# A change to a kernel

A Trainium2 kernel in raw Bass. Each change is traced through the code before it is run; then its result is given, and at the end why.

## The inputs

From the reference program:

~~~python
kernel_name = 'mk_perceiver_d1_seqx_r2_9c17eb'
~~~

The reference program's inputs, by name, type and shape:

~~~text
x: float32 [4, 128, 512]
ctx_1024: float32 [4, 2048, 512]
fside_1x1xSxS2_0: float32 [1, 1, 128, 2048]
L0_xattn_Wq: float32 [512, 512]
L0_xattn_Wk: float32 [512, 512]
L0_xattn_Wv: float32 [512, 512]
L0_xattn_Wo: float32 [512, 512]
L0_attn_lower_bound: float32 [512]
L0_attn_attn_norm_w: float32 [512]
L0_attn_w_i: float32 [512, 512]
L0_attn_w_f: float32 [512, 512]
L0_attn_w_g: float32 [512, 512]
L0_attn_g_norm_w: float32 [512]
L0_attn_w_o: float32 [512, 512]
L0_attn_mlp_norm_w: float32 [512]
L0_attn_w_gate: float32 [2816, 512]
L0_attn_w_down: float32 [512, 1408]
L0_ffn_Wr: float32 [512, 8]
L0_ffn_br: float32 [8]
L0_ffn_W1: float32 [8, 512, 2048]
L0_ffn_b1: float32 [8, 2048]
L0_ffn_W2: float32 [8, 2048, 512]
L0_ffn_b2: float32 [8, 512]
~~~

## The kernel

This version passes the check below. Parts that the changes do not touch are left out, as marked.

~~~python
from contextlib import ExitStack
import concourse.bass as bass
from concourse import mybir
F32 = mybir.dt.float32
F32R = mybir.dt.float32r
BF16 = mybir.dt.bfloat16
I32 = mybir.dt.int32
U32 = mybir.dt.uint32
ALU = mybir.AluOpType
ACT = mybir.ActivationFunctionType
AX = mybir.AxisListType
P = 128
B = 4
D = 512
DT = D // P
KEYS = 2048
HEADS = 16
DH = D // HEADS
QUAD = P // DH
CHUNK = 512
KTILES = KEYS // P
INNER = 1408
IT = INNER // P
CHUNKS = KEYS // CHUNK
BANK = 512
EXPERTS = 8
HID = 2048
HT = HID // P
STACKS = 3
PARTS = 3
SLOTS = 192
ROUNDS = -(-B * P // SLOTS)
ROUND_MAGIC = 1.5 * 2.0 ** 23
LOWEST = -3.0e38
MATS = ("i", "f", "g", "o", "gate", "down")
COLS = {"i": DT * D, "f": DT * D, "g": DT * D, "o": DT * D, "gate": DT * 2 * INNER, "down": IT * D}
FIRST = {mat: sum(COLS[m] for m in MATS[:i]) for i, mat in enumerate(MATS)}
TERN_COLS = sum(COLS.values())
GROUPS = ((0, 1), (2, 3))
class Signal:
    def __init__(self, sem):
        self.sem = sem
        self.count = 0
class Queue:
    def __init__(self, done):
        self.done = done
        self.steps = []
        self.waited = {}
        self.branch = self.join = None
    def wait(self, *marks):
        for mark in marks:
            if mark is None:
                continue
            if isinstance(mark, list):
                self.wait(*mark)
                continue
            signal, count = mark
            if self.waited.get(id(signal), 0) < count:
                self.waited[id(signal)] = count
                self.steps.append((None, (signal, count), None, None, 0))
    def quiet(self, method, *args, **named):
        self.steps.append((method, args, named, None, 0))
    def op(self, method, *args, **named):
        self.steps.append((method, args, named, self.done, 1))
        self.done.count += 1
        return (self.done, self.done.count)
    def dma(self, signal, method, *args, **named):
        self.steps.append((method, args, named, signal, 16))
        signal.count += 16
        return (signal, signal.count)
    def last(self):
        return (self.done, self.done.count) if self.done.count else None
    def emit(self, engine, steps):
        for method, args, named, signal, by in steps:
            if method is None:
                engine.wait_ge(args[0].sem, args[1])
                continue
            made = method(*args, **named)
            if signal is not None:
                made.then_inc(signal.sem, by)
    def replay(self, engine, load):
        self.emit(engine, self.steps[:self.branch])
        with engine.register("fullest") as fullest:
            engine.reg_load(fullest, load)
            with engine.If_cmp(fullest, SLOTS, "IS_GT"):
                self.emit(engine, self.steps[self.branch:self.join])
        self.emit(engine, self.steps[self.join:])
def perceiver_block(nc, a, out, debug=None):
    with ExitStack() as life:
        def sb(name, shape, dt, stack=life):
            return stack.enter_context(nc.sbuf_tensor(name, shape, dt))
        def signal(name):
            return Signal(life.enter_context(nc.semaphore(name)))
        pe, dve, act, pool, sp = nc.tensor, nc.vector, nc.scalar, nc.gpsimd, nc.sync
        T = Queue(signal("tensor_done"))
        V = Queue(signal("vector_done"))
        A = Queue(signal("scalar_done"))
        G = Queue(signal("gpsimd_done"))
        S = Queue(signal("sync_done"))
        psum = life.enter_context(nc.psum_tensor("psum", [P, 8, BANK], F32))
        ident = sb("ident", [P, P], F32)
        identb = sb("identb", [P, P], BF16)
        region_bias = ExitStack()
        biasmap = sb("biasmap", [P, KEYS], F32, region_bias)
        region_bias.close()
# ... lines 106 to 111 left out
        wsum = sb("wsum", [P, 4], F32)
        wmean = sb("wmean", [P, 2, len(MATS)], F32)
        col = sb("col", [P, 48, B], F32)
        names = {}
        def scalars(name):
            names.setdefault(name, len(names))
            assert len(names) <= 48
            return col[:, names[name], :]
        def cols(column, group):
            return column[:, group[0]:group[-1] + 1]
# ... lines 122 to 131 left out
        def rsqrt_cols(dst, src, scale, eps, after):
            G.wait(after, constants)
            m = G.op(pool.tensor_scalar, dst, src, scale, eps, ALU.mult, ALU.add)
            G.wait(m)
            return G.op(pool.tensor_tensor, dst, dst, minus_half[:, 0:dst.shape[1]], ALU.pow)
        def layernorm(dst, src, key, after):
            rstd = scalars(key)
            ready = []
            for group in GROUPS:
                for b in group:
# ... lines 142 to 144 left out
                    m = V.op(dve.bn_aggr, meanvar[:, b, :], stats[:, b, :])
                ready.append(rsqrt_cols(cols(rstd, group), meanvar[:, group[0]:group[-1] + 1, 1], 1.0, 1e-5, m))
            marks = []
            for group, m in zip(GROUPS, ready):
                V.wait(m)
                marks += [V.op(dve.tensor_scalar, dst[:, b, :], src[:, b, :], meanvar[:, b, 0:1], rstd[:, b:b + 1],
                               ALU.subtract, ALU.mult) for b in group]
            return marks
        def transpose_tile(dst, src, bank, after, bank_free, copier):
            T.wait(after, bank_free, constants)
            for k in range(DT):
                m = T.op(pe.transpose, psum[:, bank, k * P:(k + 1) * P], src[:, k * P:(k + 1) * P], ident[:, :])
            copied = psum[:, bank, :].rearrange("p (k t) -> p k t", k=DT)
            copier.wait(m)
            if copier is A:
                return A.op(act.copy, dst, copied)
            return V.op(dve.tensor_copy, dst, copied)
        region_kv, region_f, region_r = ExitStack(), ExitStack(), ExitStack()
        kT = sb("kT", [P, DT, KEYS], F32, region_kv)
        v = sb("v", [P, KTILES, D], F32, region_kv)
        region_kv.close()
        WSLOTS = 4
# ... lines 167 to 172 left out
        wv_lo = sb("wv_lo", [P, DT, D], F32R, region_r)
        region_c = ExitStack()
        ctx_raw = sb("ctx_raw", [P, DT, CHUNK], F32, region_c)
        ctx_part = sb("ctx_part", [P, 2, 2, DT, CHUNK], F32R, region_c)
# ... lines 177 to 180 left out
        PS = 2 * QUAD
        region_p = ExitStack()
        early_stack = sb("early_stack", [P, PS, KEYS], F32R, region_p)
        region_p.close()
# ... lines 185 to 187 left out
        PTS = 3
# ... lines 189 to 196 left out
        q_parts = nc.dram_tensor("q_parts", (2, D, B * P), F32, kind="Internal").ap()
        ternary_dram = nc.dram_tensor("ternary_weights", (P, TERN_COLS), BF16, kind="Internal").ap()
        attended = nc.dram_tensor("attended", (D, B * P), F32, kind="Internal").ap()
# ... lines 200 to 203 left out
        def load_ctx(b, c, free):
            S.wait(free)
            return S.dma(s_ctx, sp.dma_start, ctx_raw[:, :, :],
                         a["ctx_t"][b].rearrange("(k p) n -> p k n", p=P)[:, :, c * CHUNK:(c + 1) * CHUNK])
# ... lines 208 to 211 left out
        bias_loaded = S.dma(s_bias, sp.dma_start, biasmap[:, :], a["bias"])
        def split(hi, lo, raw, after):
            V.wait(after)
            m = V.op(dve.tensor_copy, hi, raw)
            V.wait(m)
            return V.op(dve.tensor_tensor, lo, raw, hi.bitcast(F32), ALU.subtract)
        wk_split = split(wk_hi[:, :, :], wk_lo[:, :, :], wk_sb, wk_loaded)
        WORK = (4, 5, 6)
        OUT_BANK = 7
        work_free = {w: None for w in WORK}
        turn = [0]
        def next_bank():
            w = WORK[turn[0] % len(WORK)]
            turn[0] += 1
            return w
# ... lines 227 to 231 left out
        def project_keys(c, half, ready, tiles=range(DT)):
            for m in tiles:
                w = next_bank()
                T.wait(work_free[w], ready, wk_split)
                for k in range(DT):
                    wh, wl = wk_hi[:, k, m * P:(m + 1) * P], wk_lo[:, k, m * P:(m + 1) * P]
                    T.quiet(pe.matmul, psum[:, w, :], wh, ctx_part[:, half, 0, k, :], start=(k == 0), stop=False)
                    T.quiet(pe.matmul, psum[:, w, :], wh, ctx_part[:, half, 1, k, :], start=False, stop=False)
                    done = T.op(pe.matmul, psum[:, w, :], wl, ctx_part[:, half, 0, k, :], start=False, stop=(k == DT - 1))
                A.wait(done, kT_read[m])
                kT_ready[m, c] = work_free[w] = A.op(act.copy, kT[:, m, c * CHUNK:(c + 1) * CHUNK], psum[:, w, :])
                step()
        def project_values(c, half, tiles=range(CHUNK // P)):
            for t in tiles:
# ... lines 246 to 252 left out
                if c < CHUNKS - 1:
                    V.wait(done, v_read[kt])
                    v_ready[kt] = work_free[w] = V.op(dve.tensor_copy, v[:, kt, :], psum[:, w, :])
                    step()
                else:
                    A.wait(done, v_read[kt])
                    v_ready[kt] = work_free[w] = A.op(act.copy, v[:, kt, :], psum[:, w, :])
# ... lines 260 to 270 left out
        def load_queries(n, b, g):
            S.wait(q_stored, queries_read[n % 2])
            for block, part in enumerate((0, 0, 1)):
                queries_loaded[n % 2] = S.dma(
                    s_queries[n % 2], sp.dma_start,
                    qstack[block * DH:(block + 1) * DH, n % 2, :, :].bitcast(F32),
                    q_parts[part, g * P:(g + 1) * P, b * P:(b + 1) * P].rearrange("(j d) t -> d j t", d=DH))
        def split_keys(g, free):
            V.wait(free, keys_moved, [kT_ready[g, c] for c in range(CHUNKS)])
            high = V.op(dve.tensor_copy, keys_hi[:, :], kT[:, g, :])
            G.wait(free, keys_moved, high)
            low = G.op(pool.tensor_tensor, keys_lo[:, :], kT[:, g, :], keys_hi[:, :].bitcast(F32), ALU.subtract)
            kT_read[g] = low
            keys_moved.clear()
            return high, low
        def stack_of(g, j):
            return STACKS + j if g == 0 else (QUAD * (g - 1) + j) % STACKS
        def stack_place(n, g, j):
            return early_stack[:, (QUAD * (n + 1) + j) % PS, :] if g == 0 else stack[:, stack_of(g, j), :]
        def load_stack(n, g, j, split_done, free=None):
            i = stack_of(g, j)
            high, low = split_done
            place = stack_place(n, g, j)
            S.wait(slot_free[(QUAD * (n + 1) + j) % PS] if g == 0 else [stack_read[i], free])
            for block, part, ready in ((0, keys_hi, high), (2, keys_hi, high), (1, keys_lo, low)):
                S.wait(ready)
                stack_loaded[i] = S.dma(s_stack[i], sp.dma_start,
                                        place[block * DH:(block + 1) * DH, :].bitcast(F32),
                                        part[j * DH:(j + 1) * DH, :].bitcast(F32))
            keys_moved.append(stack_loaded[i])
        def scores(n, g, j):
            h, slot, i = QUAD * g + j, (QUAD * n + j) % PS, stack_of(g, j)
# ... lines 303 to 314 left out
            def add_bias(half, lowest):
                keys = slice(half * 2 * CHUNK, (half + 1) * 2 * CHUNK)
                V.wait(done[half])
                s_free[half] = V.op(
                    dve.tensor_tensor_reduce, prob[:, slot, keys],
                    psum[:, 2 * half:2 * half + 2, :].rearrange("p a n -> p (a n)"), biasmap[:, keys], 1.0,
                    lowest, ALU.add, ALU.max, top[:, h, half:half + 1])
                return s_free[half]
            first = add_bias(0, LOWEST)
            def second_half():
                V.wait(first)
                V.wait(add_bias(1, top[:, h, 0:1]))
                return V.op(dve.tensor_scalar, top[:, h, 2:3], top[:, h, 1:2], -1.0, None, ALU.mult)
            return second_half
        def exponentials(n, g, j, negated):
            h, slot = QUAD * g + j, (QUAD * n + j) % PS
            A.wait(negated, sums_read.get(h))
            m = A.op(act.activation, prob[:, slot, :], prob[:, slot, :], ACT.Exp, bias=top[:, h, 2:3], scale=1.0,
                     accum_out=top[:, h, 3:4])
            return slot, m
        probT_read = [None] * PTS
        sums_read = {}
        def weighted_values(n, b, g, heads, quarter=None, meanwhile=None, exponentiate=None):
            half = n % 2
            outp = psum[:, OUT_BANK, half * P:(half + 1) * P]
            def turn_tile(kt):
# ... lines 341 to 345 left out
                if kt == KTILES - 1:
                    for slot, _ in heads:
                        slot_free[slot] = done
                q = V if kt in STARTS else A
                q.wait(done, probT_read[r])
                if q is A:
# ... lines 352 to 355 left out
            def multiply(kt):
                r = kt % PTS
                T.wait(moved[kt], v_ready[kt], out_read if kt == 0 else None)
                for j in range(QUAD):
                    cols = slice((QUAD * g + j) * DH, (QUAD * g + j + 1) * DH)
                    done = T.op(pe.matmul, outp[j * DH:(j + 1) * DH, :], v[:, kt, cols],
                                probT[:, r, j * P:(j + 1) * P], start=(kt == 0), stop=(kt == KTILES - 1),
                                tile_position=(0, j * DH))
                v_read[kt] = probT_read[r] = done
                return done
            result = None
            def spread_reciprocals():
                V.wait(heads[-1][1], rinv_read[half])
                m = V.op(dve.reciprocal, rinv[:, half, :], top[:, QUAD * g:QUAD * (g + 1), 3])
                for h in range(QUAD * g, QUAD * (g + 1)):
                    sums_read[h] = m
                V.wait(m, rbc_read[0])
                m = V.op(dve.tensor_copy, rbc[:, :].rearrange("p (j d) -> p j d", j=QUAD),
                         rinv[:, half, :].rearrange("p (j d) -> p j d", d=1).broadcast_to([P, QUAD, DH]))
                rinv_read[half] = m
                spread_ready[0] = m
            def turn_reciprocals():
                w = next_bank()
                T.wait(spread_ready[0], work_free[w])
                m = rbc_read[0] = T.op(pe.transpose, psum[:, w, 0:P], rbc[:, :], ident[:, :])
                A.wait(m, rT_read[0])
                rT_ready[0] = work_free[w] = A.op(act.copy, rT[:, :], psum[:, w, 0:P])
            def finish(direct=None):
                multiply(KTILES - 2)
                product = multiply(KTILES - 1)
                V.wait(rT_ready[0], product, attended_stored[half])
                dst = oT[:, half, :] if direct is None else direct
                m = rT_read[0] = out_read[half] = V.op(dve.tensor_tensor, dst, outp, rT[:, :], ALU.mult)
                if direct is not None:
                    return
                S.wait(m)
                attended_stored[half] = S.dma(s_attended[half], sp.dma_start,
                                              attended[g * P:(g + 1) * P, b * P:(b + 1) * P], oT[:, half, :])
# ... lines 394 to 413 left out
        def finish_quad(direct=None):
            if unfinished:
                unfinished.pop()(direct)
        STARTS = (0, 3, 7, 11, KTILES)
# ... lines 418 to 423 left out
        def ternary_steps(mats, size):
# ... lines 425 to 428 left out
            mark = {}
            def load():
                S.wait(slot_free)
                for mat in mats:
                    source = rows(a[weights_raw[mat]])
                    at = (first[mat] + 1) * size
                    mark["raw"] = S.dma(s_raw, sp.dma_start,
                                        prob_flat[:, at:at + COLS[mat]].rearrange("p (k n) -> p k n",
                                                                                  n=source.shape[2]), source)
            def add_up(mat, part, parts):
                width = COLS[mat] // parts
                at = (first[mat] + 1) * size + part * width
                V.wait(mark["raw"])
                column = mats.index(mat) * parts + part
                mark["sum"] = V.op(dve.tensor_reduce, wsum[:, column:column + 1], prob_flat[:, at:at + width], AX.X,
                                   ALU.add, apply_absolute_value=True)
# ... lines 445 to 458 left out
            def round_piece(p):
                mat = pieces[p][0]
                i = MATS.index(mat)
                A.wait(mark["mean"])
                m = A.op(act.activation, raw(p), raw(p), ACT.Identity, bias=magic[:, 0:1], scale=wmean[:, 1, i:i + 1])
                V.wait(m)
                mark[p] = V.op(dve.tensor_scalar, raw(p), raw(p), ROUND_MAGIC - 1.0, ROUND_MAGIC + 1.0, ALU.max,
                               ALU.min)
            def finish_piece(p):
                A.wait(mark[p], A.last())
                mark["made"] = A.op(act.activation, result(p), raw(p), ACT.Identity, bias=magic[:, 1:2], scale=1.0)
            def store():
                nonlocal slot_free, ternary_stored
                n = len(pieces)
                S.wait(mark["made"])
                ternary_stored = S.dma(
                    s_ternary, sp.dma_start,
                    ternary_dram[:, FIRST[mats[0]]:FIRST[mats[0]] + n * size].rearrange("p (n s) -> p n s", n=n),
                    prob_flat[:, 0:n * size].rearrange("p (n s) -> p n s", n=n).bitcast(BF16)[:, :, 0:size])
                slot_free = [[ternary_stored, V.last(), A.last()]] * PS
# ... lines 479 to 484 left out
                def both(p=p):
                    if p < len(pieces):
                        round_piece(p)
                    if p:
                        finish_piece(p - 1)
# ... lines 490 to 492 left out
        WINDOWS = {1: (("i", "f", "g", "o"), DT * D), 2: (("gate",), INNER), 3: (("down",), INNER)}
        steps = []
        def step():
            if steps:
                steps.pop(0)()
        def split_chunk(number):
            nonlocal ctx_loaded
            half = number % 2
            V.wait(ctx_read[half])
            ready = split(ctx_part[:, half, 0, :, :], ctx_part[:, half, 1, :, :], ctx_raw[:, :, :], ctx_loaded)
            if (number + 1) % CHUNKS:
                ctx_loaded = load_ctx(number // CHUNKS, (number + 1) % CHUNKS, ready)
            return ready
# ... lines 506 to 601 left out
        for b in range(B):
            w = next_bank()
            T.wait(work_free[w], wo_loaded, attended_loaded, out_read if b == B - 1 else None)
            for g in range(DT):
                done = T.op(pe.matmul, psum[:, w, :], attended_sb[:, g, b * P:(b + 1) * P], wo_sb[:, g, :],
                            start=(g == 0), stop=(g == DT - 1))
            V.wait(done, x_loaded)
            m = work_free[w] = V.op(dve.tensor_tensor, x1[:, b, :], psum[:, w, :], x_again[:, b, :], ALU.add)
            x1_ready.append(m)
        attention_over = [q.last() for q in (T, V, A, G)]
        region_2 = ExitStack()
        sb("place_of_ternary", [P, TERN_COLS], BF16, region_2)
        tern = {mat: ternary[:, FIRST[mat]:FIRST[mat] + COLS[mat]].rearrange(
            "p (k n) -> p k n", n=2 * INNER if mat == "gate" else D) for mat in MATS}
        z_int = sb("z_int", [P, B, INNER], BF16, region_2)
        z_intT = sb("z_intT", [P, IT, B * P], BF16, region_2)
# ... lines 618 to 640 left out
        def bank():
            bank_turn[0] += 1
            return bank_turn[0] % 8
        def squares(key, src, width, marks):
            ready = []
            for group in GROUPS:
                for b in group:
                    A.wait(marks[b], A.last())
                    m = A.op(act.activation, junk[:, 0:width], src(b), ACT.Square,
                             accum_out=scalars(key)[:, b:b + 1])
                m = rsqrt_cols(cols(scalars(key), group), cols(scalars(key), group), 1.0 / width, 1e-6, m)
                ready += [m] * len(group)
            return ready
        def quantize(key, src, dst, width, marks):
# ... lines 655 to 657 left out
            for b in range(B):
                V.wait(marks[b])
                peaks.append(V.op(dve.tensor_reduce, peak[:, b:b + 1], src(b), AX.X, ALU.max,
                                  apply_absolute_value=True))
            rounded, steps = [], []
            for group in GROUPS:
                part = lambda column: cols(column, group)
# ... lines 665 to 667 left out
                m = V.op(dve.tensor_scalar, part(quantum), part(peak), 1e-5, 1.0 / 127.0, ALU.max, ALU.mult)
                steps.append(m)
                V.wait(m)
                m = V.op(dve.reciprocal, part(factor), part(quantum))
# ... lines 672 to 677 left out
            for b in range(B):
                V.wait(rounded[b])
                out_marks.append(V.op(dve.tensor_scalar, dst(b), src(b), ROUND_MAGIC, 127.0, ALU.subtract, ALU.min))
            return out_marks, quantum, steps
        def turn_integers(dst, src, tiles, marks):
            done = []
            for b in range(B):
                copied = []
                for k0 in range(0, tiles, 4):
# ... lines 687 to 690 left out
                    for k in ks:
                        m = T.op(pe.transpose, half[:, (k - k0) * P:(k - k0 + 1) * P], src(b)[:, k * P:(k + 1) * P],
                                 identb[:, :])
                    q = V if (b + k0 // 4) % 2 else A
                    q.wait(m)
                    args = (dst[:, k0:ks[-1] + 1, b * P:(b + 1) * P],
                            half[:, 0:len(ks) * P].rearrange("p (k t) -> p k t", t=P))
                    m = bank_free[w] = (V.op(dve.tensor_copy, *args) if q is V else A.op(act.copy, *args))
                    copied.append(m)
                done.append(copied)
            return done
        def token_scale(i, quantum, mat, after):
            V.wait(after)
            k = MATS.index(mat)
            return V.op(dve.tensor_scalar, tok[:, i, :], quantum, wmean[:, 0, k:k + 1], None, ALU.mult)
        tern_ready = {n: tern_loaded for n in MATS}
        resid_ready = layernorm(resid, x1, "rstd1", x1_ready)
        def normalised(key, gain):
            rr, ready = squares(key, lambda b: resid[:, b, :], D, resid_ready), []
            for b in range(B):
                V.wait(rr[b], small)
                ready.append(V.op(dve.scalar_tensor_tensor, work[:, b, :], resid[:, b, :],
                                  scalars(key)[:, b:b + 1], gains[:, gain, :], ALU.mult, ALU.mult))
            return ready
        ready = normalised("rr", 0)
        ready, quantum, step = quantize("qa", lambda b: work[:, b, :], lambda b: q_int[:, b, :], D, ready)
        turned = turn_integers(q_intT, lambda b: q_int[:, b, :], DT, ready)
        w = bank()
        V.wait(step)
        m = V.op(dve.tensor_copy, spread[:, :, :],
                 quantum.rearrange("p (b t) -> p b t", t=1).broadcast_to([P, B, P]))
# ... lines 722 to 729 left out
        for c in range(DT):
# ... lines 731 to 751 left out
            m = V.op(dve.scalar_tensor_tensor, scan[:, 0, c, :], scan[:, 1, c, :], 1.0, scan[:, 0, c, :],
                     ALU.subtract, ALU.mult, reverse0=True)
            V.wait(m)
            for b in range(B):
                span = slice(b * P, (b + 1) * P)
                m = V.op(dve.tensor_tensor_scan, scan[:, 2, c, span], scan[:, 1, c, span], scan[:, 0, c, span], 0.0,
                         ALU.mult, ALU.add)
            state_ready.append(m)
        g_scaled = token_scale(0, quantum, "g", step)
        g_ready = {}
        for b in range(B):
# ... lines 763 to 781 left out
        for b in range(B):
# ... lines 783 to 785 left out
            V.wait(m)
            ready.append(V.op(dve.tensor_tensor, work[:, b, :], work[:, b, :], swish_g[:, b, :], ALU.mult))
        ready, quantum, step = quantize("qo", lambda b: work[:, b, :], lambda b: q_int[:, b, :], D, ready)
        turned = turn_integers(q_intT, lambda b: q_int[:, b, :], DT, ready)
        o_scaled = token_scale(1, quantum, "o", step)
        def ternary_product(mat, srcT, tiles, scaled, i, marks):
            out_marks = []
            for b in range(B):
# ... lines 794 to 799 left out
                m = bank_free[w] = V.op(dve.scalar_tensor_tensor, resid[:, b, :], psum[:, w, :], tok[:, i, b:b + 1],
                                        resid[:, b, :], ALU.mult, ALU.add)
                out_marks.append(m)
            return out_marks
        resid_ready = ternary_product("o", q_intT, DT, o_scaled, 1, turned)
        ready = normalised("rm", 2)
        ready, quantum, step = quantize("qm", lambda b: work[:, b, :], lambda b: q_int[:, b, :], D, ready)
        turned = turn_integers(q_intT, lambda b: q_int[:, b, :], DT, ready)
        gate_scaled = token_scale(2, quantum, "gate", step)
        raws_done = [V.last(), A.last()]
        z = scan[:, :, :, :].rearrange("p a c t -> p (a c t)")[:, 0:B * INNER].rearrange("p (b n) -> p b n", b=B)
        z_ready = []
        for b in range(B):
            for lo in range(0, INNER, BANK):
# ... lines 814 to 827 left out
                m = bank_free[w_up] = V.op(dve.scalar_tensor_tensor, dst, psum[:, w_up, 0:n_], tok[:, 2, b:b + 1],
                                           dst, ALU.mult, ALU.mult)
            z_ready.append(m)
        V.wait(raws_done)
        ready, quantum, step = quantize("qz", lambda b: z[:, b, :], lambda b: z_int[:, b, :], INNER, z_ready)
        turned = turn_integers(z_intT, lambda b: z_int[:, b, :], IT, ready)
        z_scaled = token_scale(3, quantum, "down", step)
        resid_ready = ternary_product("down", z_intT, IT, z_scaled, 3, turned)
        x2_ready = []
        for b in range(B):
            V.wait(resid_ready[b])
            x2_ready.append(V.op(dve.tensor_tensor, x1[:, b, :], x1[:, b, :], resid[:, b, :], ALU.add))
        region_2.close()
        x1_ready = x2_ready
        phase2_over = [q.last() for q in (T, V, A, G)]
        wslot += [sb(f"wslot{i}", [P, DT * HID], F32) for i in range(2, WSLOTS)]
        xm = sb("xm", [P, B, D], F32)
        xm_hi = sb("xm_hi", [P, B, D], F32R)
        xm_lo = sb("xm_lo", [P, B, D], F32R)
        route = ExitStack()
        xmT = sb("xmT", [P, DT, B * P], F32, route)
        route.close()
        hidden = sb("hidden", [P, HT, SLOTS], F32)
        wr = sb("wr", [P, DT, EXPERTS], F32)
        br = sb("br", [P, EXPERTS], F32)
        b1 = sb("b1", [P, EXPERTS, HT], F32)
        b2 = sb("b2", [EXPERTS, D], F32)
        iota_e = sb("iota_e", [P, EXPERTS], F32)
        iota_s = sb("iota_s", [P, SLOTS], F32)
        before = sb("before", [P, P], BF16)
        onesb = sb("onesb", [P, P], BF16)
        logits = sb("logits", [P, B, EXPERTS], F32)
        best = sb("best", [P, B, 8], F32)
        best_at = sb("best_at", [P, B, 8], U32)
        best_atf = sb("best_atf", [P, B, 2], F32)
        gates2 = sb("gates2", [P, B, 4], F32)
        onehot = sb("onehot", [P, B, 2, EXPERTS], F32)
        gate = sb("gate", [P, B, EXPERTS], F32)
        gateT = sb("gateT", [EXPERTS, B * P], F32)
        chosen = sb("chosen", [P, B, EXPERTS], F32)
        chosenb = sb("chosenb", [P, B, EXPERTS], BF16)
        place = sb("place", [P, B, EXPERTS], F32)
        load = sb("load", [P, 1], I32)
        pick = sb("pick", [P, 2, B, 2, SLOTS], F32R)
        picked = sb("picked", [P, 2, DT, SLOTS], F32)
        pickT = sb("pickT", [P, 2, B * P], F32R)
        slot_gate = sb("slot_gate", [P, 2, 2], F32)
        yT = sb("yT", [P, DT, SLOTS], F32)
        y_hi = sb("y_hi", [P, 2, D], F32R)
        y_lo = sb("y_lo", [P, 2, D], F32R)
        STILES = [(st, min(P, SLOTS - st * P)) for st in range(-(-SLOTS // P))]
        s_w = [signal(f"weights{i}_in") for i in range(WSLOTS)]
        w_free = [attention_over, attention_over, phase2_over, phase2_over]
        w_turn = [0]
        def load_weights(source):
            i = w_turn[0] % WSLOTS
            w_turn[0] += 1
            S.wait(w_free[i])
            return i, S.dma(s_w[i], sp.dma_start, wslot[i][:, :].rearrange("p (k n) -> p k n", n=source.shape[1]),
                            source.rearrange("(k p) n -> p k n", p=P))
        def expert_loads(e):
            return load_weights(a["w1"][e]), load_weights(a["w2"][e])
# ... lines 890 to 892 left out
        S.dma(s_route, sp.dma_start, wr[:, :, :], a["wr"].rearrange("(k p) e -> p k e", p=P))
        S.dma(s_route, sp.dma_start, br[:, :], a["br"].rearrange("(o e) -> o e", o=1).broadcast_to([P, EXPERTS]))
        S.dma(s_route, sp.dma_start, b1[:, :, :], a["b1_t"])
        route_loaded = S.dma(s_route, sp.dma_start, b2[:, :], a["b2"])
# ... lines 897 to 899 left out
        V.wait(phase2_over)
        G.op(pool.iota, iota_e[:, :], [[1, EXPERTS]], base=0, channel_multiplier=0,
             allow_small_or_imprecise_dtypes=True)
        G.op(pool.iota, iota_s[:, :], [[1, SLOTS]], base=1, channel_multiplier=0,
             allow_small_or_imprecise_dtypes=True)
        m = G.op(pool.memset, onesb[:, :], 1.0)
# ... lines 906 to 908 left out
        OUT = range(4)
        RING = (4, 5, 6, 7)
        bank_free = {w: phase2_over for w in range(8)}
        ring_turn = [0]
        def ring():
            ring_turn[0] += 1
            return RING[ring_turn[0] % len(RING)]
        normed = layernorm(xm, x1, "rstd2", x2_ready)
        for b in range(B):
            w = ring()
            m = bank_free[w] = transpose_tile(xmT[:, :, b * P:(b + 1) * P], xm[:, b, :], w, normed[b], bank_free[w],
                                              A)
            xmT_ready = m
        w = ring()
        T.wait(xmT_ready, route_loaded, bank_free[w])
        for b in range(B):
            for k in range(DT):
                m = T.op(pe.matmul, psum[:, w, b * EXPERTS:(b + 1) * EXPERTS], xmT[:, k, b * P:(b + 1) * P],
                         wr[:, k, :], start=(k == 0), stop=(k == DT - 1))
        V.wait(m, route_constants)
        for b in range(B):
            m = V.op(dve.tensor_tensor, logits[:, b, :], psum[:, w, b * EXPERTS:(b + 1) * EXPERTS], br[:, :], ALU.add)
        routed = bank_free[w] = m
        V.wait(m)
        for b in range(B):
            m = V.op(dve.max, best[:, b, :], logits[:, b, :])
        V.wait(m)
        diff = V.op(dve.tensor_tensor, gates2[:, :, 0], best[:, :, 1], best[:, :, 0], ALU.subtract)
        for b in range(B):
            m = V.op(dve.max_index, best_at[:, b, :], best[:, b, :], logits[:, b, :])
        A.wait(diff)
        expd = A.op(act.activation, gates2[:, :, 1], gates2[:, :, 0], ACT.Exp)
        V.wait(m)
        m = V.op(dve.tensor_copy, best_atf[:, :, :], best_at[:, :, 0:2])
        V.wait(m)
        for b in range(B):
            for i in range(2):
                m = V.op(dve.tensor_scalar, onehot[:, b, i, :], iota_e[:, :], best_atf[:, b, i:i + 1], None,
# ... lines 947 to 962 left out
            m = V.op(dve.scalar_tensor_tensor, gate[:, b, :], onehot[:, b, 1, :], gates2[:, b, 3:4], gate[:, b, :],
                     ALU.mult, ALU.add)
        gate_ready = m
        w = ring()
        T.wait(chosen_ready, bank_free[w])
        for b in range(B):
            for earlier in range(b):
                T.quiet(pe.matmul, psum[:, w, b * EXPERTS:(b + 1) * EXPERTS], onesb[:, :], chosenb[:, earlier, :],
                        start=(earlier == 0), stop=False)
            T.quiet(pe.matmul, psum[:, w, b * EXPERTS:(b + 1) * EXPERTS], before[:, :], chosenb[:, b, :],
                    start=(b == 0), stop=True)
        for b in range(B):
            m = T.op(pe.matmul, psum[:, w, B * EXPERTS:(B + 1) * EXPERTS], onesb[:, :], chosenb[:, b, :],
                     start=(b == 0), stop=(b == B - 1))
        V.wait(m)
        m = V.op(dve.scalar_tensor_tensor, place[:, :, :].rearrange("p b e -> p (b e)"), psum[:, w, 0:B * EXPERTS],
                 1.0, chosen[:, :, :].rearrange("p b e -> p (b e)"), ALU.add, ALU.mult)
        place_ready = m
        load_ready = bank_free[w] = V.op(dve.tensor_reduce, load[:, :], psum[:, w, B * EXPERTS:(B + 1) * EXPERTS],
                                         AX.X, ALU.max)
        V.wait(normed)
        m = V.op(dve.tensor_copy, xm_hi[:, :, :], xm[:, :, :])
        V.wait(m)
        xm_ready = V.op(dve.tensor_tensor, xm_lo[:, :, :], xm[:, :, :], xm_hi[:, :, :].bitcast(F32), ALU.subtract)
        w = ring()
        T.wait(gate_ready, bank_free[w])
        for b in range(B):
            m = T.op(pe.transpose, psum[0:EXPERTS, w, b * P:(b + 1) * P], gate[:, b, :], ident[:, :])
        A.wait(m)
        gateT_ready = bank_free[w] = A.op(act.copy, gateT[:, :], psum[0:EXPERTS, w, :])
        class Last:
            pick = [None, None]
            picked = [None, None]
            pickT = slot_gate = hidden = yT = y = None
        def gather(pair, r, half):
            for b in range(B):
                for i in range(2):
                    V.wait(place_ready, Last.pick[half])
                    e = 2 * pair + i
                    picks = V.op(dve.tensor_scalar, pick[:, half, b, i, :], iota_s[:, :], float(r * SLOTS),
                                 place[:, b, e:e + 1], ALU.add, ALU.is_equal)
            for k in range(DT):
                w = ring()
                T.wait(picks, xm_ready, bank_free[w])
                for b in range(B):
                    for part in (xm_hi, xm_lo):
                        m = T.op(pe.matmul, psum[:, w, 0:2 * SLOTS], part[:, b, k * P:(k + 1) * P],
                                 pick[:, half, b, :, :].rearrange("p i s -> p (i s)"),
                                 start=(b == 0 and part is xm_hi), stop=(b == B - 1 and part is xm_lo))
                A.wait(m, Last.picked)
                m = bank_free[w] = A.op(act.copy, picked[:, :, k, :],
                                        psum[:, w, 0:2 * SLOTS].rearrange("p (i s) -> p i s", i=2))
            return m
        def hidden_layer(e, i, slot_mark, gathered):
            slot, loaded = slot_mark
            w1 = wslot[slot][:, :].rearrange("p (k n) -> p k n", k=DT)
            marks = []
            for h in range(HT):
                w = ring()
                T.wait(loaded, gathered, bank_free[w])
                for k in range(DT):
                    m = T.op(pe.matmul, psum[:, w, 0:SLOTS], w1[:, k, h * P:(h + 1) * P], picked[:, i, k, :],
                             start=(k == 0), stop=(k == DT - 1))
                if h % 2:
                    A.wait(m, Last.hidden)
                    m2 = A.op(act.activation, hidden[:, h, :], psum[:, w, 0:SLOTS], ACT.Relu, bias=b1[:, e, h:h + 1])
                else:
                    V.wait(m, Last.hidden)
                    m2 = V.op(dve.tensor_scalar, hidden[:, h, :], psum[:, w, 0:SLOTS], b1[:, e, h:h + 1], 0.0,
                              ALU.add, ALU.max)
                bank_free[w] = m2
                marks.append(m2)
            w_free[slot] = Last.picked[i] = m
            return marks
        def output_layer(slot_mark, hidden_ready):
            slot, loaded = slot_mark
            w2 = wslot[slot][:, :].rearrange("p (h n) -> p h n", h=HT)
            for k in range(DT):
                w = ring()
                T.wait(loaded, bank_free[w])
                for h in range(HT):
                    T.wait(hidden_ready[h])
                    m = T.op(pe.matmul, psum[:, w, 0:SLOTS], w2[:, h, k * P:(k + 1) * P], hidden[:, h, :],
                             start=(h == 0), stop=(h == HT - 1))
                q = A if k % 2 else V
                q.wait(m, Last.yT)
                out_mark = bank_free[w] = (A.op(act.copy, yT[:, k, :], psum[:, w, 0:SLOTS]) if q is A else
                                           V.op(dve.tensor_copy, yT[:, k, :], psum[:, w, 0:SLOTS]))
            w_free[slot] = Last.hidden = m
            return [V.last(), A.last()]
        first_scatter = [True]
        def slot_tables(e, i, half):
            for st, rows_ in STILES:
                w = ring()
                T.wait(bank_free[w])
                for b in range(B):
                    m = T.op(pe.transpose, psum[0:rows_, w, b * P:(b + 1) * P],
                             pick[:, half, b, i, st * P:st * P + rows_].bitcast(F32), ident[:, :])
                V.wait(m, Last.pickT)
                bank_free[w] = V.op(dve.tensor_copy, pickT[0:rows_, st, :], psum[0:rows_, w, :])
            w = ring()
            T.wait(gate_ready, bank_free[w])
            for st, rows_ in STILES:
                for b in range(B):
                    m = T.op(pe.matmul, psum[0:rows_, w, st:st + 1],
                             pick[:, half, b, i, st * P:st * P + rows_].bitcast(F32), gate[:, b, e:e + 1],
                             start=(b == 0), stop=(b == B - 1))
            Last.pick[half] = m
            V.wait(m, Last.slot_gate)
            for st, rows_ in STILES:
                m = bank_free[w] = V.op(dve.tensor_copy, slot_gate[0:rows_, st, i:i + 1], psum[0:rows_, w, st:st + 1])
            return m
        def scatter(i, yT_ready, tables):
            for st, rows_ in STILES:
                w = ring()
                T.wait(yT_ready, bank_free[w])
                for k in range(DT):
                    m = Last.yT = T.op(pe.transpose, psum[0:rows_, w, k * P:(k + 1) * P],
                                       yT[:, k, st * P:st * P + rows_], ident[:, :])
                A.wait(m, tables, Last.y)
                m = A.op(act.activation, y_hi[0:rows_, st, :], psum[0:rows_, w, :], ACT.Copy,
                         scale=slot_gate[0:rows_, st, i:i + 1])
                V.wait(m, Last.y)
                m = bank_free[w] = V.op(dve.scalar_tensor_tensor, y_lo[0:rows_, st, :], psum[0:rows_, w, :],
                                        slot_gate[0:rows_, st, i:i + 1], y_hi[0:rows_, st, :].bitcast(F32),
                                        ALU.mult, ALU.subtract)
            Last.slot_gate = m
            T.wait(m)
            for b in OUT:
                T.wait(bank_free[b])
                for st, rows_ in STILES:
                    for part in (y_hi, y_lo):
                        m = T.op(pe.matmul, psum[:, b, :], pickT[0:rows_, st, b * P:(b + 1) * P],
                                 part[0:rows_, st, :], start=(first_scatter[0] and st == 0 and part is y_hi),
                                 stop=False, skip_group_check=True)
            first_scatter[0] = False
            Last.y = Last.pickT = m
        def experts_round(r, preloaded):
            waiting = None
            for pair in range(EXPERTS // 2):
                half = pair % 2
                gathered = gather(pair, r, half)
                for i in range(2):
                    e = 2 * pair + i
                    w1_mark, w2_mark = preloaded.pop((r, e)) if (r, e) in preloaded else expert_loads(e)
                    hidden_ready = hidden_layer(e, i, w1_mark, gathered)
                    if waiting:
                        scatter(*waiting)
                    tables = slot_tables(e, i, half)
                    yT_ready = output_layer(w2_mark, hidden_ready)
                    if e + 2 < EXPERTS:
                        preloaded[r, e + 2] = expert_loads(e + 2)
                    waiting = (i, yT_ready, tables)
            scatter(*waiting)
        experts_round(0, loads)
        everyone = (T, V, A, G, S)
        state = [q.last() for q in (T, V, A, G)]
        known = {q: dict(q.waited) for q in everyone}
        for q, name in zip(everyone, ("tensor", "vector", "scalar", "gpsimd", "sync")):
            q.wait(load_ready)
            q.branch = len(q.steps)
            known[q] = dict(q.waited)
            q.done = signal(name + "_extra_done")
        s_w = [signal(f"extra_weights{i}_in") for i in range(WSLOTS)]
        saved_bank_free = dict(bank_free)
        for r in range(1, ROUNDS):
            loads = {(r, 0): expert_loads(0), (r, 1): expert_loads(1)}
            experts_round(r, loads)
        for q, name in zip(everyone, ("tensor", "vector", "scalar", "gpsimd", "sync")):
            q.join = len(q.steps)
            q.waited = known[q]
            q.done = signal(name + "_end_done")
        T.wait(gateT_ready, route_loaded)
        out_ready = []
        for b in OUT:
            m = T.op(pe.matmul, psum[:, b, :], gateT[:, b * P:(b + 1) * P], b2[:, :], start=False, stop=True,
                     skip_group_check=True)
            V.wait(m)
            out_ready.append(V.op(dve.tensor_tensor, x1[:, b, :], psum[:, b, :], x1[:, b, :], ALU.add))
        s_out = signal("out_stored")
        for b in range(B):
            S.wait(out_ready[b])
            stored = S.dma(s_out, sp.dma_start, out[b], x1[:, b, :])
        S.wait(stored)
        block = life.enter_context(nc.Block())
        @block.tensor
        def _(engine):
            T.replay(engine, load[0:1, 0:1])
        @block.vector
        def _(engine):
            V.replay(engine, load[0:1, 0:1])
        @block.scalar
        def _(engine):
            A.replay(engine, load[0:1, 0:1])
        @block.gpsimd
        def _(engine):
            G.replay(engine, load[0:1, 0:1])
        @block.sync
        def _(engine):
            S.replay(engine, load[0:1, 0:1])
def lay_out(i):
    import numpy as np
    c = lambda t: np.ascontiguousarray(np.asarray(t))
    return {
        "x": c(i["x"]), "ctx_t": c(np.asarray(i["ctx_1024"]).transpose(0, 2, 1)),
        "bias": c(np.asarray(i["fside_1x1xSxS2_0"]).reshape(P, KEYS)),
        "wq": c(i["L0_xattn_Wq"]), "wk": c(i["L0_xattn_Wk"]), "wv": c(i["L0_xattn_Wv"]), "wo": c(i["L0_xattn_Wo"]),
        "attn_norm": c(i["L0_attn_attn_norm_w"]), "g_norm": c(i["L0_attn_g_norm_w"]),
        "mlp_norm": c(i["L0_attn_mlp_norm_w"]), "lower": c(np.asarray(i["L0_attn_lower_bound"]).reshape(DT, P).T),
        "wr": c(i["L0_ffn_Wr"]), "br": c(i["L0_ffn_br"]), "w1": c(i["L0_ffn_W1"]), "w2": c(i["L0_ffn_W2"]),
        "b1_t": c(np.asarray(i["L0_ffn_b1"]).reshape(EXPERTS, HT, P).transpose(2, 0, 1)), "b2": c(i["L0_ffn_b2"]),
        "w_i_t": c(np.asarray(i["L0_attn_w_i"]).T), "w_f_t": c(np.asarray(i["L0_attn_w_f"]).T),
        "w_g_t": c(np.asarray(i["L0_attn_w_g"]).T), "w_o_t": c(np.asarray(i["L0_attn_w_o"]).T),
        "w_gate_t": c(np.asarray(i["L0_attn_w_gate"]).T), "w_down_t": c(np.asarray(i["L0_attn_w_down"]).T),
    }
def kernel(**inputs):
    import concourse.bacc as bacc
    from concourse.bass_utils import run_bass_kernel_spmd
    nc = bacc.Bacc("TRN2", target_bir_lowering=False, num_devices=1, dynamic_dma_scratch_size=1024)
    arrays = {f"in_{name}": t for name, t in lay_out(inputs).items()}
    args = {name[3:]: nc.dram_tensor(name, t.shape, mybir.dt.from_np(t.dtype), kind="ExternalInput").ap()
            for name, t in arrays.items()}
    out = nc.dram_tensor("out_x", (B, P, D), F32, kind="ExternalOutput").ap()
    perceiver_block(nc, args, out)
    return run_bass_kernel_spmd(nc, [arrays], core_ids=[0]).results[0]["out_x"]
~~~

## The check

Each version is built for the chip and then run in the instruction-level simulator with its race detector on. The run must end, and the outputs must be finite and agree with the reference within bounds. A version can fail by a data race, a semaphore race, a deadlock, NaN or inf, wrong values, a read of memory that it has not written, or a refusal by the build. The simulator fills memory that was never written with NaN and refuses most reads of bytes that still belong to an earlier tile. The race detector takes semaphore waits and drains, with what follows from them, as order. Queue order serves between TensorE's matmuls and transposes, except in the row-tile case below; on another engine it does not order a compute instruction's write after an earlier compute instruction's read, whatever the distance. It also counts as data races, when nothing orders them, two engines on one PSUM bank and 32-partition quadrant, reads included; two matmuls from different row tiles of one tiling mode into one bank and quadrant; and two Pool instructions in which different Q7 cores both read or both write the same 16 partitions, the cores being counted from each operand's start partition. A wait on an engine's compute instruction covers its earlier compute instructions. Most reads of SBUF or PSUM bytes last written under another tensor's name are refused, padding included.

## Change 1, to the kernel above

~~~diff
--- before.py
+++ after.py
@@ -29,6 +29,7 @@
 STACKS = 3
 PARTS = 3
 SLOTS = 192
+FEW = P
 ROUNDS = -(-B * P // SLOTS)
 ROUND_MAGIC = 1.5 * 2.0 ** 23
 LOWEST = -3.0e38
@@ -41,11 +42,18 @@
     def __init__(self, sem):
         self.sem = sem
         self.count = 0
+EITHER = "either"
+def narrowed(step):
+    method, args, named, signal, by = step
+    if method is None:
+        return step
+    return (method, tuple(arg[:, 0:FEW] if arg.shape[-1] == SLOTS else arg for arg in args), named, signal, by)
 class Queue:
     def __init__(self, done):
         self.done = done
         self.steps = []
         self.waited = {}
+        self.count_step = None
         self.branch = self.join = None
     def wait(self, *marks):
         for mark in marks:
@@ -60,6 +68,12 @@
                 self.steps.append((None, (signal, count), None, None, 0))
     def quiet(self, method, *args, **named):
         self.steps.append((method, args, named, None, 0))
+    def begin_either(self):
+        self.either = len(self.steps)
+    def end_either(self, expert):
+        inside = self.steps[self.either:]
+        del self.steps[self.either:]
+        self.steps.append((EITHER, inside, expert, None, 0))
     def op(self, method, *args, **named):
         self.steps.append((method, args, named, self.done, 1))
         self.done.count += 1
@@ -75,11 +89,26 @@
             if method is None:
                 engine.wait_ge(args[0].sem, args[1])
                 continue
+            if method is EITHER:
+                with engine.If_cmp(self.counts[named], FEW, "IS_GT"):
+                    self.emit(engine, args)
+                with engine.If_cmp(self.counts[named], FEW, "IS_LE"):
+                    self.emit(engine, [narrowed(step) for step in args])
+                continue
             made = method(*args, **named)
             if signal is not None:
                 made.then_inc(signal.sem, by)
-    def replay(self, engine, load):
-        self.emit(engine, self.steps[:self.branch])
+    def replay(self, engine, load, counts):
+        with ExitStack() as registers:
+            self.counts = []
+            if self.count_step is None:
+                self.emit(engine, self.steps[:self.branch])
+            else:
+                self.emit(engine, self.steps[:self.count_step])
+                for e in range(EXPERTS):
+                    self.counts.append(registers.enter_context(engine.register(f"tokens{e}")))
+                    engine.reg_load(self.counts[e], counts[0:1, e:e + 1])
+                self.emit(engine, self.steps[self.count_step:self.branch])
         with engine.register("fullest") as fullest:
             engine.reg_load(fullest, load)
             with engine.If_cmp(fullest, SLOTS, "IS_GT"):
@@ -867,6 +896,7 @@
         chosen = sb("chosen", [P, B, EXPERTS], F32)
         chosenb = sb("chosenb", [P, B, EXPERTS], BF16)
         place = sb("place", [P, B, EXPERTS], F32)
+        counts = sb("counts", [P, EXPERTS], I32)
         load = sb("load", [P, 1], I32)
         pick = sb("pick", [P, 2, B, 2, SLOTS], F32R)
         picked = sb("picked", [P, 2, DT, SLOTS], F32)
@@ -925,6 +955,10 @@
             for k in range(DT):
                 m = T.op(pe.matmul, psum[:, w, b * EXPERTS:(b + 1) * EXPERTS], xmT[:, k, b * P:(b + 1) * P],
                          wr[:, k, :], start=(k == 0), stop=(k == DT - 1))
+        V.wait(normed)
+        hi = V.op(dve.tensor_copy, xm_hi[:, :, :], xm[:, :, :])
+        V.wait(hi)
+        xm_ready = V.op(dve.tensor_tensor, xm_lo[:, :, :], xm[:, :, :], xm_hi[:, :, :].bitcast(F32), ALU.subtract)
         V.wait(m, route_constants)
         for b in range(B):
             m = V.op(dve.tensor_tensor, logits[:, b, :], psum[:, w, b * EXPERTS:(b + 1) * EXPERTS], br[:, :], ALU.add)
@@ -978,12 +1012,9 @@
         m = V.op(dve.scalar_tensor_tensor, place[:, :, :].rearrange("p b e -> p (b e)"), psum[:, w, 0:B * EXPERTS],
                  1.0, chosen[:, :, :].rearrange("p b e -> p (b e)"), ALU.add, ALU.mult)
         place_ready = m
+        V.op(dve.tensor_copy, counts[:, :], psum[:, w, B * EXPERTS:(B + 1) * EXPERTS])
         load_ready = bank_free[w] = V.op(dve.tensor_reduce, load[:, :], psum[:, w, B * EXPERTS:(B + 1) * EXPERTS],
                                          AX.X, ALU.max)
-        V.wait(normed)
-        m = V.op(dve.tensor_copy, xm_hi[:, :, :], xm[:, :, :])
-        V.wait(m)
-        xm_ready = V.op(dve.tensor_tensor, xm_lo[:, :, :], xm[:, :, :], xm_hi[:, :, :].bitcast(F32), ALU.subtract)
         w = ring()
         T.wait(gate_ready, bank_free[w])
         for b in range(B):
@@ -1013,8 +1044,10 @@
                 m = bank_free[w] = A.op(act.copy, picked[:, :, k, :],
                                         psum[:, w, 0:2 * SLOTS].rearrange("p (i s) -> p i s", i=2))
             return m
-        def hidden_layer(e, i, slot_mark, gathered):
+        def hidden_layer(e, i, slot_mark, gathered, r):
             slot, loaded = slot_mark
+            if r == 0:
+                T.begin_either()
             w1 = wslot[slot][:, :].rearrange("p (k n) -> p k n", k=DT)
             marks = []
             for h in range(HT):
@@ -1033,9 +1066,13 @@
                 bank_free[w] = m2
                 marks.append(m2)
             w_free[slot] = Last.picked[i] = m
+            if r == 0:
+                T.end_either(e)
             return marks
-        def output_layer(slot_mark, hidden_ready):
+        def output_layer(slot_mark, hidden_ready, e, r):
             slot, loaded = slot_mark
+            if r == 0:
+                T.begin_either()
             w2 = wslot[slot][:, :].rearrange("p (h n) -> p h n", h=HT)
             for k in range(DT):
                 w = ring()
@@ -1049,6 +1086,8 @@
                 out_mark = bank_free[w] = (A.op(act.copy, yT[:, k, :], psum[:, w, 0:SLOTS]) if q is A else
                                            V.op(dve.tensor_copy, yT[:, k, :], psum[:, w, 0:SLOTS]))
             w_free[slot] = Last.hidden = m
+            if r == 0:
+                T.end_either(e)
             return [V.last(), A.last()]
         first_scatter = [True]
         def slot_tables(e, i, half):
@@ -1105,15 +1144,17 @@
                 for i in range(2):
                     e = 2 * pair + i
                     w1_mark, w2_mark = preloaded.pop((r, e)) if (r, e) in preloaded else expert_loads(e)
-                    hidden_ready = hidden_layer(e, i, w1_mark, gathered)
+                    hidden_ready = hidden_layer(e, i, w1_mark, gathered, r)
                     if waiting:
                         scatter(*waiting)
                     tables = slot_tables(e, i, half)
-                    yT_ready = output_layer(w2_mark, hidden_ready)
+                    yT_ready = output_layer(w2_mark, hidden_ready, e, r)
                     if e + 2 < EXPERTS:
                         preloaded[r, e + 2] = expert_loads(e + 2)
                     waiting = (i, yT_ready, tables)
             scatter(*waiting)
+        T.wait(load_ready)
+        T.count_step = len(T.steps)
         experts_round(0, loads)
         everyone = (T, V, A, G, S)
         state = [q.last() for q in (T, V, A, G)]
@@ -1147,19 +1188,19 @@
         block = life.enter_context(nc.Block())
         @block.tensor
         def _(engine):
-            T.replay(engine, load[0:1, 0:1])
+            T.replay(engine, load[0:1, 0:1], counts)
         @block.vector
         def _(engine):
-            V.replay(engine, load[0:1, 0:1])
+            V.replay(engine, load[0:1, 0:1], counts)
         @block.scalar
         def _(engine):
-            A.replay(engine, load[0:1, 0:1])
+            A.replay(engine, load[0:1, 0:1], counts)
         @block.gpsimd
         def _(engine):
-            G.replay(engine, load[0:1, 0:1])
+            G.replay(engine, load[0:1, 0:1], counts)
         @block.sync
         def _(engine):
-            S.replay(engine, load[0:1, 0:1])
+            S.replay(engine, load[0:1, 0:1], counts)
 def lay_out(i):
     import numpy as np
     c = lambda t: np.ascontiguousarray(np.asarray(t))
~~~

### Trace

1. The diff, hunk by hunk.
- `FEW = P` is the constant 128.
- `EITHER`, `narrowed`, `count_step`, `begin_either` and `end_either` fold a run of queue steps into one tuple.
- `emit` gains two `If_cmp` bodies, on count > 128 and count <= 128. `replay` gains `counts` and eight registers `tokens0..7`.
- `counts` is a new SBUF tensor [128, 8] I32, 32 bytes per partition.
- The `xm_hi`/`xm_lo` split moves up, ahead of the logits additions.
- A `tensor_copy` into `counts` is added from `psum[:, w, 32:40]`.
- `hidden_layer` and `output_layer` bracket their T steps when `r == 0`, touching ring banks 4 to 7.
- `T.wait(load_ready)` and `T.count_step` are added before round 0.
- Five `replay` calls pass `counts`.

2. Folding. Does the tuple fit `emit`? `(EITHER, inside, expert, None, 0)` unpacks with `args` as the step list and `named` as the expert number. The test `method is EITHER` precedes the call, and `self.counts[named]` picks the register. `end_either` deletes the run before appending, so nothing is emitted twice. Inside `hidden_layer` only `T.wait` and `T.op` reach T; the A and V steps go to their own queues. The bracket closes before `scatter` and `slot_tables`, so there is no nesting.

3. Semaphores. Can the two bodies leave different counts? Expert 0's hidden layer has 16 values of h times 4 of k, which is 64 matmuls with 64 increments in either body. The output layer has 4 times 16, again 64. `narrowed` returns waits unchanged and keeps `signal, by`. Exactly one body runs, since IS_GT and IS_LE are complementary and nothing rewrites the register between them. `waited` was filled at trace time, and a later deduplicated wait relies on one that stands in both bodies. The numbers agree on either path.

4. Narrowing. Which operands are cut? In `hidden_layer` the output is `psum[:, w, 0:SLOTS]`, shape [128, 192], and the moving operand `picked[:, i, k, :]` is also [128, 192]. Both become [128, 128]. The stationary `w1[:, k, h*P:(h+1)*P]` ends in 128 and stays. In `output_layer` `hidden[:, h, :]` is cut and the `w2` slice stays at 128. The contraction is over 128 partitions in both, so the matmuls remain legal, each within one bank.

5. Readers were not narrowed. A and V still read `psum[:, w, 0:SLOTS]`, so columns 128..191 come from an earlier occupant. Are those bytes written and finite? `gather` runs four consecutive `ring()` turns, k = 0..3, covering all four ring banks. It writes `psum[:, w, 0:384]` on all 128 partitions, under the one tensor name `psum`. For expert 0's hidden layer each bank's columns 128..191 therefore hold gathered activations. The Trainium skill's PSUM page states that a `first_mm` matmul clears bits, not data, and that unwritten bytes stay readable. The stale columns are initialised and finite.

6. Later occupants: for expert 1, a ring bank may hold slot-table transposes, gate sums, yT transposes or hidden products, all finite fp32. Partial-row writes (64 rows of `STILES` tile 1) leave the other partitions' finite gathered values. The middle experts 2, 4 and 6 are preceded by a fresh gather. The last, expert 7, sees leftovers of the same kind.

7. Do stale columns change the answer? `hidden[:, h, 128:192]` becomes relu(stale + b1), finite. The narrowed output layer does not read it. `yT[:, k, 128:192]` copies stale PSUM. `scatter` transposes those as tile `st = 1`, slots 128..191, and multiplies by `slot_gate[0:64, 1, i]`. With a count of at most 128, `place` is at most 128. `iota_s` has base 1, so slot index s matches place s + 1, and the highest filled slot is 127. Pick columns 128..191 are zero, so `slot_gate` there is 0 and `y_hi` = stale * 0 = 0. `y_lo` = 0 - 0, and the `pickT` rows are also zero. The contribution is zero for finite values.

8. Boundaries. Count 128 takes the narrow body and uses slots 0..127 exactly. Count 129 takes the full body. Count 200 takes the full body and also triggers the extra rounds, where `r == 0` is false and no bracket is made.

9. Order of the stale read. The reader waits on the last matmul of its bank, and a wait on an engine's compute instruction covers its earlier compute instructions, including the old writer of columns 128..191. The next overwriter waits on `bank_free[w]`, the reader's mark. No bank is shared by two engines without a wait.

10. `counts`. Who writes it before `reg_load`? V copies `psum[:, w, 32:40]` after `V.wait(m)`, m being the last `onesb` matmul. It goes fp32 PSUM to int32 SBUF, with whole numbers up to 512, so the conversion is exact. The sum over partitions and over b gives the count in every row, row 0 included. `load_ready` is the following V instruction, and `T.wait(load_ready)` precedes `count_step`. T's eight `reg_load`s come after that wait, and the wait covers the copy. `bank_free[w]` is the later reduce, so the bank is not reused under the copy.

11. Cycle? `load_ready` depends on count matmuls issued on T earlier, and on V work fed by earlier T, A, G and S steps. Nothing it needs comes after `count_step`, so no cycle forms. The later `q.wait(load_ready)` on T is deduplicated harmlessly, since the wait stands before the branch.

12. Moved split. It now uses the name `hi`, so `m` still names the last logits matmul at `V.wait(m, route_constants)`. `V.wait(normed)` moved with it, and `V.wait(hi)` separates the copy from the subtraction. Could `xm_hi`/`xm_lo` overlay phase 2 memory? `V.wait(phase2_over)` stands before the norm and covers T, V, A and G. `gather` waits on `picks`, a later V mark, and on `xm_ready`, so the move satisfies its reader. After the removal, `place_ready = m` is already taken and `m` is next assigned by a transpose.

13. Registers. For V, A, G and S `count_step` is None and the emission equals the old one. On T eight registers live until `branch`, after which `fullest` is taken. The EITHER tuples all lie between `count_step` and `branch`, so the counts exist whenever read. The spelling "IS_LE" and the number of registers are not settled by the printed lines; the Trainium skill does not say.

14. Space. Growth is 32 bytes per partition. The complete total cannot be formed because several allocations are left out.

15. Forecast. No certain fault was found. The riskiest new access is the full-width read of ring banks after a narrow matmul. It is closed by the gather's `psum[:, w, 0:2 * SLOTS]` write to all four banks and by the zero `slot_gate` of slots from 128 up. The remaining doubt lies in the builder's handling of the branches. The version is expected to pass.

Verdict before the run: it passes the check (chance of passing: 85 in 100).

### Result

The version passed the check.

## Why change 1 passed

A near version deadlocked:

~~~text
DeadlockException: Deadlock detected!
simulate(): machine quiescent with 17 timeline(s) still parked — deadlock:
  core 0 I-13075: parked on SemWait { wait: SyncWait { sync_type: semaphore, id: 134, ant_name: Some("tensor_extra_done"), wait_mode: sem_ge_imm, wait_value: Some(36), wait_reg: None }, receive_overhead_ns: 11 }
  core 0 I-15484: parked on SemWait { wait: SyncWait { sync_type: semaphore, id: 134, ant_name: Some("tensor_extra_done"), wait_mode: sem_ge_imm, wait_value: Some(8), wait_reg: None }, receive_overhead_ns: 8 }
[cut]
~~~

From that version to this one:

~~~diff
--- before.py
+++ after.py
@@ -102,6 +102,8 @@
         with ExitStack() as registers:
             self.counts = []
-            self.emit(engine, self.steps[:self.count_step])
-            if self.count_step is not None:
+            if self.count_step is None:
+                self.emit(engine, self.steps[:self.branch])
+            else:
+                self.emit(engine, self.steps[:self.count_step])
                 for e in range(EXPERTS):
                     self.counts.append(registers.enter_context(engine.register(f"tokens{e}")))
~~~

The change is safest or weakest in `replay`. Only T gets a `count_step`; on V, A, G and S it stays `None`. The passing version tests for that and emits `self.steps[:self.branch]`, so the extra rounds are emitted only inside `If_cmp(fullest, SLOTS, "IS_GT")`.

The near version called `self.emit(engine, self.steps[:self.count_step])` with no test. In Python a slice ending in `None` is the whole list, so those four queues were given whatever extra-round steps and tails they hold with no branch around them, and two waits of those extra rounds stay parked in the message. T still had its extra rounds under the branch, and evidently skipped them, since nothing raised `tensor_extra_done`.

The counts fit. In an extra round the first `gather` block is 4 x 2 = 8 matmuls, which `A.wait(m, Last.picked)` waits for. All four blocks are 32, and `hidden_layer` at `h = 0` adds 4, giving 36, which its `V.wait(m, Last.hidden)` waits for. So I-15484 (8) is likely on A and I-13075 (36) on V; the message does not name the queues. The deciding rule is the slice and the unmatched wait, from the code and the message.

The narrowing holds separately: both bodies give 64 increments, and unfilled slots from 128 up have zero `pick` columns, so finite stale PSUM is multiplied by zero.

On a chip. No chip run of this version is shown, and a pass in the simulator leaves that open.

The trace in hindsight. The forecast was right. Step 13 decided it: "For V, A, G and S `count_step` is None and the emission equals the old one" is exactly where the near version broke, though the step did not say what a `None` slice end would do. Steps 3, 7 and 10 close the branch counts, the stale columns and the order of `counts`. The pass settles step 13's doubt that the build takes "IS_LE" and the eight registers, and step 14's unformed space total. Counts above 192, with the extra rounds, are not shown by the result.

To carry over. When a replay function cuts a step list at an index that only one queue sets, check what the slice does for the queues where it is `None`: an end of `None` takes the whole list, guarded steps included.
